# A change to a kernel

A Trainium2 kernel in raw Bass for eight cores. Each change is traced through the code before it is run; then its result is given, and at the end why.

## The kernel

This version passes the check below. Parts that the changes do not touch are left out, as marked.

~~~python
from contextlib import ExitStack
import concourse.bass as bass
from concourse import mybir
# ... lines 4 to 19 stand in the diff
    2: (("cur", "softmax"),),
    3: (("cur", "softmax"), ("first", "first_k_rows", 1)),
    4: (("cur", "softmax"), ("next", "load_x"), ("cur", "v", 0, 1)),
# ... lines 23 to 38 left out
SCHEDULE = {
    0: (("prev", "values", 0, 3), ("cur", "softmax"), ("prev", "values", 3, 4), ("prev", "gate_heads", 0, 3),
        ("prev", "move_h"), ("prev", "gate_heads", 3, 4), ("next", "load_x"), ("cur", "v", 0, 1), ("next", "gray")),
# ... lines 42 to 49 left out
    8: (("prev", "add_project"), ("next", "q", 1, 3), ("cur", "softmax"), ("prev", "norm2"), ("next", "q", 3, 4)),
    9: (("cur", "softmax"), ("next", "k", 0, 1), ("next", "sum_q"), ("next", "root_q", 1, 2)),
    10: (("next", "root_q", 0, 1), ("cur", "softmax"), ("next", "k", 1, 4)),
    11: (("cur", "softmax"), ("next", "sum_k"), ("prev", "xn2_t"), ("next", "root_k", 0, 1)),
    12: (("cur", "softmax"), ("prev", "add_b2"), ("prev", "ffn_up", 0, 1), ("next", "dots1", 0, 8),
        ("next", "root_k", 1, 2), ("next", "dots1", 8, 16)),
    13: (("cur", "softmax"), ("next", "k_rows"), ("next", "dots0", 0, 4), ("prev", "ffn_up", 1, 2),
        ("next", "dots0", 4, 8)),
    14: (("cur", "softmax"), ("prev", "ffn_up", 2, 4)),
    15: (("prev", "ffn_down", 0, 2), ("cur", "softmax"), ("prev", "add_output")),
}
LAST_SCHEDULE = {
    0: (("prev", "values", 0, 1), ("prev", "gate_heads", 0, 1), ("prev", "values", 1, 2),
        ("prev", "gate_heads", 1, 2), ("cur", "softmax"), ("prev", "values", 2, 4), ("cur", "v", 0, 1)),
    1: (("prev", "gate_heads", 2, 3), ("cur", "softmax")),
    2: (("cur", "softmax"), ("prev", "move_h"), ("prev", "gate_heads", 3, 4)),
# ... lines 66 to 68 left out
    6: (("cur", "softmax"), ("prev", "project")),
    7: (("prev", "add_project"), ("cur", "softmax")),
    8: (("cur", "v", 4, 5), ("cur", "softmax")),
    9: (("cur", "softmax"),),
# ... lines 73 to 79 stand in the diff
}
OWN_STEPS = ("own_values", "own_project", "own_norm", "own_xn_t", "own_b2", "own_up", "own_down")
FIRST_STEPS = (("first_edges", 0), ("first_moments", 0), ("first_edges", 1), ("first_moments", 1), ("first_norm", 0),
# ... lines 83 to 89 left out
    def __call__(self, sem, events=1):
        self.seen[sem.name] = (sem, self.seen.get(sem.name, (sem, 0))[1] + events)
        return self.seen[sem.name][1]
    def peek(self, sem, events=1):
# ... lines 94 to 99 left out
def vit_layer(nc, x, scharr, Wq, Wk, Wv, W_pre, W_post, mem_k, mem_v, head_scale, Wg, bg, Wo, w1, b1, w2, b2, out):
    B, C, N, D = x.shape
    H, MEM, DH = mem_k.shape
    HD = H * DH
    KT = D // P
    TT = N // P
    FT = HD // P
    WF = w1.shape[1] // P
    J = MEM + N
    R = P // H
    NB = N // R
    NP = NB // 2
    J0 = MEM + P
    I1 = P - R
    REST = J - 2 * P
    assert H * R == P and TT == 2 and KT == 2 and 2 * DH == P and WF == FT == 8 and 0 < REST <= R
    def cols(b):
        return MEM + R * (b + 1)
    ORDER = [p for n in range(NP // 2) for p in (NP - 1 - n, n)]
    LAST_ORDER = ORDER[:5] + [6, 4, 7, 2, 5, 3, 9, 11, 8, 10, 12]
    assert NP == 16 and sorted(LAST_ORDER) == sorted(ORDER)
    FIRST_ORDER = [2, 6, 4, 3, 0, 5, 1, 15, 13, 14, 11, 12, 9, 10, 8, 7]
    assert sorted(FIRST_ORDER) == sorted(ORDER) and FIRST_ORDER[-1] == ORDER[-1] and LAST_ORDER[:AHEAD + 2] == ORDER[:AHEAD + 2]
    def later(s, n, order):
        return ((s + n) % NP, order if s + n < NP else ORDER)
    def before(s, order):
        return (s - 1, order) if s else (NP - 1, ORDER)
    def new_tile(s, order):
        return all((p < NP // 2) != (order[s] < NP // 2) for p in order[:s])
# ... lines 129 to 134 stand in the diff
            return "all", 0, 0
        drop = n - TOPK
        low = drop // 8 + 1
        return ("low", low, drop % 8) if low < 8 else ("top", TOPK // 8, 7)
    with ExitStack() as ctx:
        def sb(name, shape):
            return ctx.enter_context(nc.sbuf_tensor(name, shape, F32))
        def sem(name):
            return ctx.enter_context(nc.semaphore(name))
# ... lines 144 to 153 left out
        post_mix = sb("post_mix", [P, P])
        table_warm = sb("table_warm", [P, 1])
        future = sb("future", [P, R])
        half_sel = sb("half_sel", [P, 2])
        power = sb("power", [P, 1])
        x_in = sb("x_in", [P, C, TT, D])
# ... lines 160 to 165 left out
        xn = sb("xn", [P, TT, D])
# ... lines 167 to 177 left out
        scores = sb("scores", [P, 4, 2, J])
        probs = sb("probs", [P, 2, 2, J])
        work = sb("work", [P, 2, J])
        mix_n = sb("mix_n", [P, 2, 2, P])
# ... lines 182 to 184 left out
        stats = sb("stats", [P, TT, 6])
        mv = sb("mv", [P, 2, TT, 2])
        rstd = sb("rstd", [P, 2, TT])
# ... lines 188 to 204 stand in the diff
        roots = {"q": root_q, "k": root_k}
        v_rest = edge_hi[0:REST, :]
        pt_rest = edge_lo[0:REST].rearrange("p a b c -> p (a b c)")[:, 0:H * R].rearrange("p (h r) -> p h r", h=H)
        banks = [ctx.enter_context(nc.psum_tensor(f"bank{i}", [P, 512], F32)) for i in range(4)]
        score_ps = [ctx.enter_context(nc.psum_tensor(f"score_ps{i}", [P, 512], F32)) for i in range(2)]
        pt_ps = [ctx.enter_context(nc.psum_tensor(f"pt_ps{i}", [P, 512], F32)) for i in range(2)]
# ... lines 211 to 222 left out
        gray_halo = sem("gray_halo")
        const_pe = sem("const_pe")
        const_act = sem("const_act")
# ... lines 226 to 235 stand in the diff
        first_x_here = sem("first_x_here")
        first_gray = sem("first_gray")
        x_here = sem("x_here")
# ... lines 239 to 265 left out
        by_row_here = [sem(f"by_row_here{i}") for i in range(2)]
        by_row_scaled = [sem(f"by_row_scaled{i}") for i in range(2)]
        by_row_free = [sem(f"by_row_free{i}") for i in range(2)]
# ... lines 269 to 276 stand in the diff
        pt_full = [sem(f"pt_full{k}") for k in range(2)]
        pt_free = [sem(f"pt_free{k}") for k in range(2)]
        block = ctx.enter_context(nc.Block())
        ONE_BANK = ("project", "xn_t", "xn2_t", "sum_q", "sum_k", "k_rows", "own_project", "own_xn_t", "own_down")
        TWO_BANKS = ("first_edges", "own_values", "own_up")
        CHUNKS = ("values", "v", "gate", "edges", "q", "k", "dots1", "dots0", "ffn_up")
        HALF_BANK = ("first_q", "first_k")
        TILE_BANK = ("mem_k", "first_xn_t", "first_sum_q", "first_sum_k", "first_k_rows")
        def units(whose, step, *part):
            if step in ONE_BANK or step == "ffn_down" and part[0] == 0:
                return [step]
            if step in TWO_BANKS:
                return [f"{step}.{n}" if whose == "own" else f"{step}.{part[0]}.{n}" for n in range(2)]
# ... lines 290 to 294 left out
        def rotate(steps, among=(0, 1, 2, 3)):
            names = [u for step in steps for u in units(*step)]
            return {u: among[n % len(among)] for n, u in enumerate(names)}
# ... lines 298 to 304 left out
        def run(eng, settle, prologue, background, core, after=None):
# ... lines 306 to 334 left out
        def _(sp):
            tally = Tally(sp)
            def prologue():
# ... lines 338 to 365 left out
                for dst, src in ((wg_sb, Wg), (w1_sb, w1)):
                    sp.dma_start(dst[:], src.rearrange("(k p) n -> p k n", p=P)).then_inc(loaded_pe, 16)
                sp.dma_start(w2_sb[:], w2.rearrange("(k p) n -> p k n", p=P)).then_inc(loaded_pe, 16)
            def regroup(s, order):
# ... lines 370 to 375 left out
                for k in range(2):
                    b = 2 * p + k
                    src = dots0 if b < NB // 2 else dots1
                    i0 = R * (b % (NB // 2))
                    sp.dma_start(by_row[:, r, k, 0:n], src[i0:i0 + R, :, 0:n]).then_inc(by_row_here[r], 16)
# ... lines 381 to 398 left out
        def _(pool):
            tally = Tally(pool)
            def chain(ins):
                ins.then_inc(pool_step, 1)
# ... lines 403 to 436 left out
            def constants():
# ... lines 438 to 451 left out
                for e in range(2):
                    chain(pool.tensor_scalar(dots0[mem, 0, DH * e:DH * e + DH], dots1[mem, 5 + e, 0:DH], total[mem, 0, 1:2], 1.0,
                                             ALU.mult, ALU.mult))
                pool.sem_inc(const_pe, 1)
                pool.sem_inc(const_act, 1)
            def normalise_prepare(w, t0=0, t1=TT):
                pool.wait_ge(mv_ready, tally(mv_ready, t1 - t0))
                rs, sh = rstd[:, w, t0:t1], shift[:, w, t0:t1]
                chain(pool.tensor_scalar(rs, mv[:, w, t0:t1, 1], LN_EPS, 1.0, ALU.add, ALU.mult))
                chain(pool.tensor_tensor(rs, rs, power[:].to_broadcast([P, t1 - t0]), ALU.pow))
                chain(pool.tensor_tensor(sh, mv[:, w, t0:t1, 0], rs, ALU.mult))
                chain(pool.tensor_scalar(sh, sh, -1.0, 1.0, ALU.mult, ALU.mult))
                pool.sem_inc(rstd_ready, 1)
            def inverse_root(norms):
                chain(pool.tensor_scalar(norms, norms, NORM_EPS * NORM_EPS, 1.0, ALU.max, ALU.mult))
                chain(pool.tensor_tensor(norms, norms, power[:].to_broadcast([P, H]), ALU.pow))
            def spread_root(t):
                inverse_root(root_k[:, t])
                chain(pool.tensor_scalar(k_spread[:, t].rearrange("p (r h) -> p r h", h=H),
                                         root_k[:, t].unsqueeze(1).to_broadcast([P, R, H]), 1.0, 1.0, ALU.mult, ALU.mult))
            def mask_future(s, order):
                pool.wait_ge(scores_copied, tally(scores_copied))
# ... lines 474 to 480 stand in the diff
                if s == 0 or order is FIRST_ORDER and new_tile(s, order):
                    pool.wait_ge(k_rows_ready, tally(k_rows_ready))
                pool.wait_ge(by_row_here[r], tally(by_row_here[r], 32))
                keys = by_row[:, r, :, MEM:n]
                ins = pool.tensor_tensor(keys, keys, k_rows[:, 0:n - MEM].unsqueeze(1).to_broadcast([P, 2, n - MEM]), ALU.mult)
                if s < NP - 1:
                    ins.then_inc(by_row_scaled[r], 1)
                    return
                chain(ins)
                pool.sem_inc(by_row_scaled[r], 1)
                pool.sem_inc(k_rows_free, 1)
            def core(s, order, first, last):
                if s is None:
                    scale_rows(0, order)
                    for n in range(AHEAD):
                        scale_rows(n + 1, order)
                        mask_future(n, order)
# ... lines 498 to 505 stand in the diff
                    rs = rstd[:, 0, lo:lo + 1]
                    chain(pool.tensor_scalar(rs, mv[:, 0, lo, 1:2], LN_EPS, 1.0, ALU.add, ALU.mult))
                    chain(pool.tensor_tensor(rs, rs, power[:], ALU.pow))
                    pool.sem_inc(rstd_tile, 1)
                if step == "own_norm" and lo == 0:
# ... lines 511 to 519 left out
                if step == "scale_wo":
                    pool.wait_ge(loaded_wo, tally(loaded_wo, 16))
                    for f in range(FT):
                        chain(pool.tensor_scalar(wo_sb[:, f, :], wo_sb[:, f, :], head_scale_in[:, f:f + 1], 0.5, ALU.mult, ALU.mult))
                if step == "own_b2":
                    pool.wait_ge(xn2_done, tally(xn2_done))
                    chain(pool.tensor_tensor(h_new[:, lo], h_new[:, lo], b2_sb[:], ALU.add))
# ... lines 527 to 563 left out
        def _(pe):
# ... lines 565 to 587 left out
            def score_products(s, order):
# ... lines 589 to 592 left out
                for at, ks, n in score_parts(p):
                    mm = pe.matmul(score_ps[r][:, at:at + len(ks) * n], pre_mix[:], by_row[:, r, ks[0]:ks[-1] + 1, 0:n],
                                   start=True, stop=True)
                mm.then_inc(score_full[r], 1)
            def post_products(s, order):
                for k in range(2):
                    b = 2 * order[s] + k
                    n = cols(b)
                    pe.wait_ge(mix_ready, tally(mix_ready))
                    pe.wait_ge(pt_free[k], tally(pt_free[k]))
                    tiles = [(j, min(j + P, n)) for j in range(0, n, P)]
                    for t, (j0, j1) in enumerate(tiles):
                        last_mm = pe.matmul(pt_ps[k][0:j1 - j0, P * t:P * t + P], probs[:, s % 2, k, j0:j1], mix_n[:, s % 2, k, :],
                                            start=True, stop=True)
                    last_mm.then_inc(pt_full[k], 1)
            def core(s, order, first, last):
                if s is None:
                    for n in range(AHEAD):
# ... lines 611 to 617 stand in the diff
                if lo == 0:
                    for k in range(2):
                        pe.wait_ge(pt_free[k], tally.peek(pt_free[k]))
                    pe.wait_ge(mem_v_here, tally(mem_v_here, 16))
                for g in range(lo, hi):
                    u = f"values.{g}"
                    ps = take_bank(u)
                    for f in (2 * g, 2 * g + 1):
                        for n, (vals, pt, i0) in enumerate(((v_sb[:, 0], pt0, 0), (v_sb[:, 1], pt1, I1), (v_rest, pt_rest, N - R))):
# ... lines 627 to 631 left out
            def project():
# ... lines 633 to 635 left out
                for t in range(TT):
# ... lines 637 to 649 left out
            def sums_of_squares(u, of, tiles):
                ps = take_bank(u)
                for t in tiles:
                    for f in range(FT):
                        at = H * t + 2 * f
# ... lines 655 to 695 left out
            def background(step, i, lo=0, hi=1):
# ... lines 697 to 708 left out
                if step == "own_up":
                    copied("own_xn_t")
                    for n, full_sem in enumerate((pe_act, pe_dve)):
# ... lines 712 to 768 left out
                if step == "ffn_down":
# ... lines 770 to 778 left out
                    if hi == TT:
                        mm.then_inc(pe_dve[BANK["ffn_down"]], 1)
# ... lines 781 to 826 left out
                if step == "first_k_rows":
                    pe.wait_ge(k_root_ready, tally(k_root_ready))
                    u = f"{step}.{lo}"
                    pe.transpose(take_bank(u)[:, 0:P], k_spread[:, lo, :], ident[:]).then_inc(pe_act[BANK[u]], 1)
                if step == "k_rows":
                    pe.wait_ge(k_root_ready, tally(k_root_ready))
                    ps = take_bank(step)
                    for t in range(TT):
                        mm = pe.transpose(ps[:, P * t:P * t + P], k_spread[:, t, :], ident[:])
                    mm.then_inc(pe_act[BANK[step]], 1)
                if step == "dots0":
                    for u in range(lo, hi):
                        copied(f"first_k.0.{u // 4}" if i is None else f"k.{u // 2}")
                        h = 4 * (u // 2) + u % 2
                        dots(f"first_dots0.{u}" if i is None else f"dots0.{u}", 0, [h, h + 2], J0)
            run(pe, tally.settle, prologue, background, core, lambda: post_products(NP - 1, LAST_ORDER))
        @block.scalar
        def _(act):
            tally = Tally(act)
            at = {}
# ... lines 847 to 849 left out
            def both(ins, u, ready):
                ins.then_inc(act_step, 1)
                act.wait_ge(act_step, tally(act_step))
                act.sem_inc(bank_free[BANK[u]], 1)
                act.sem_inc(ready, 1)
            def free(ins, u):
                ins.then_inc(bank_free[BANK[u]], 1)
# ... lines 857 to 863 stand in the diff
                act.activation(table_warm[:], table_warm[:], ACT.Exp)
            def constants():
                act.wait_ge(const_act, tally(const_act))
                ps = full("mem_k.0")
                for e in range(2):
                    rows = slice(DH * e, DH * e + DH)
                    src = ps[rows, 0:H * MEM].rearrange("p (f e m) -> p f e m", e=2, m=MEM)[:, :, e, :]
# ... lines 871 to 900 stand in the diff
                    n = cols(b)
                    act.wait_ge(pt_full[k], tally(pt_full[k]))
                    for t, j0 in enumerate(range(0, n, P)):
                        m = min(P, n - j0)
                        src = pt_ps[k][0:m, P * t:P * t + P].rearrange("p (r h) -> p h r", h=H)
                        dst = (pt0[0:m, :, R * b:R * b + R], pt1[0:m, :, R * b - I1:R * b - I1 + R] if b >= NB // 2 - 1 else None,
                               pt_rest)[t]
                        ins = act.copy(dst, src)
                    ins.then_inc(pt_free[k], 1)
            def core(s, order, first, last):
# ... lines 911 to 923 stand in the diff
                act.wait_ge(rstd_ready, tally(rstd_ready))
                for t in range(TT):
                    act.activation(xn[:, t], src[:, t], ACT.Identity, bias=shift[:, w, t:t + 1], scale=rstd[:, w, t:t + 1]
                                   ).then_inc(xn_ready, 1)
            def background(step, i, lo=0, hi=1):
                if step == "own_norm" and lo == 0:
                    act.wait_ge(rstd_ready, tally(rstd_ready))
                    act.activation(xn[:, lo], h_new[:, lo], ACT.Identity, bias=shift[:, 0, lo:lo + 1], scale=rstd[:, 0, lo:lo + 1]
# ... lines 932 to 934 left out
                if step == "first_edges":
                    for k, dst in enumerate((h_new, h_mid)):
                        u = f"{step}.{lo}.{k}"
                        ins = act.activation(dst[:, lo], full(u)[:, 0:D], ACT.Abs, scale=0.5)
                        both(ins, u, abs_ready) if k == 1 else free(ins, u)
                if step == "first_xn_t":
                    u = f"{step}.{lo}"
                    free(act.copy(xn_t[:, :, MEM + P * lo:MEM + P * lo + P], full(u)[:, 0:KT * P].rearrange("p (c n) -> p c n", c=KT)), u)
                if step in ("first_q", "first_k"):
                    toks = slice(P * lo, P * lo + P)
                    fs = slice(FT // 2 * hi, FT // 2 * (hi + 1))
                    dst = q_t if step == "first_q" else k_t[:, :, MEM:J]
                    u = f"{step}.{lo}.{hi}"
                    ps = full(u)[:].rearrange("p (f n) -> p f n", n=P)
                    act.copy(dst[:, fs, toks], ps)
                    free(act.activation(squares[step[-1]][:, fs, toks], ps, ACT.Square), u)
                if step in ("first_sum_q", "first_sum_k"):
                    u = f"{step}.{lo}"
                    both(act.copy(roots[step[-1]][:, lo], full(u)[:, H * lo:H * lo + H]), u, sums_ready)
                if step == "first_k_rows":
                    u = f"{step}.{lo}"
                    both(act.copy(k_rows[:, P * lo:P * lo + P], full(u)[:, 0:P]), u, k_rows_ready)
                if step == "own_xn_t":
                    ps = full(step)
                    both(act.copy(xn_t[:, :, P * lo:P * lo + P], ps[:, 0:KT * P].rearrange("p (c n) -> p c n", c=KT)), step, xn2_done)
                if step == "own_up":
                    u = "own_up.0"
                    ps = full(u)
                    for f in range(WF // 2):
                        ins = act.activation(q_t[:, f, P * lo:P * lo + P], ps[:, P * f:P * f + P], ACT.Relu, bias=b1_sb[:, f:f + 1])
                    free(ins, u)
                if step == "load_x":
# ... lines 967 to 975 stand in the diff
                    for h in range(lo, hi):
                        u = f"first_dots1.{h}" if i is None else f"dots1.{h}"
                        ps = full(u)
                        ins = act.mul(dots1[:, h, :], ps[:, 0:J], root_q[:, 1, h:h + 1])
                        both(ins, u, dots_ready) if h == H - 1 else free(ins, u)
                if step == "dots0":
                    for n in range(lo, hi):
                        u = f"first_dots0.{n}" if i is None else f"dots0.{n}"
                        ps = full(u)
                        h = 4 * (n // 2) + n % 2
                        for e in range(2):
                            ins = act.mul(dots0[:, h + 2 * e, :], ps[:, J0 * e:J0 * e + J0], root_q[:, 0, h + 2 * e:h + 2 * e + 1])
                        both(ins, u, dots_ready) if n == 7 else free(ins, u)
                if step == "k_rows":
                    ps = full(step)
                    act.wait_ge(k_rows_free, tally(k_rows_free))
                    both(act.copy(k_rows[:], ps[:, 0:N]), step, k_rows_ready)
                if step == "v":
                    for n in range(lo, hi):
# ... lines 995 to 997 left out
                        if n == 4:
                            for g in range(4):
                                ins = act.copy(v_rest[:, HD // 4 * g:HD // 4 * (g + 1)], ps[32 * g:32 * g + REST, 0:HD // 4])
                            free(ins, u)
                            continue
                        ins = act.copy(v_sb[:, jt, 512 * half:512 * half + 512], ps[:])
# ... lines 1004 to 1006 left out
                        ins.then_inc(act_step, 1)
# ... lines 1008 to 1011 left out
                if step == "gate":
                    for n in range(lo, hi):
                        u = f"gate.{n}"
                        ps = full(u)
                        for e in range(2):
                            f = 2 * n + e
                            ins = act.activation(gate_t[:, f, :], ps[:, N * e:N * e + N], ACT.Tanh,
                                                 bias=half_bg[:, f:f + 1], scale=0.5)
# ... lines 1020 to 1027 left out
                if step == "edges":
                    if lo == 0:
                        act.wait_ge(h_kept, tally(h_kept))
                    for k, dst in ((0, h_new[:]), (1, abs_v))[lo:hi]:
                        u = f"edges.{k}"
                        ps = full(u)
                        ins = act.activation(dst, halves(ps), ACT.Abs, scale=0.5)
                        both(ins, u, abs_ready) if k == 1 else free(ins, u)
                if step == "ffn_up":
                    for n in range(lo, hi):
                        u = f"ffn_up.{n}"
                        ps = full(u)
                        for e in range(2):
                            f = 2 * n + e
                            ins = act.activation(wide[:, f, :], ps[:, N * e:N * e + N], ACT.Relu, bias=b1_sb[:, f:f + 1])
# ... lines 1043 to 1047 left out
                if step in ("q", "k"):
                    dst = q_t if step == "q" else k_t[:, :, MEM:J]
# ... lines 1050 to 1058 left out
            act.wait_ge(out_stored, tally(out_stored, 16 * (1 + TT)))
        @block.vector
        def _(dve):
# ... lines 1062 to 1065 left out
            def make_first_gray():
                dve.wait_ge(first_x_here, tally(first_x_here, 16))
                inner = gray[:, :, 1:D + 1]
                dve.tensor_scalar(inner, x_in[:, 0], GRAY[0], None, ALU.mult).then_inc(dve_step, 1)
# ... lines 1070 to 1077 left out
            def prologue():
                dve.wait_ge(loaded_filters, tally(loaded_filters, 16))
                dve.wait_ge(taps_ready, tally(taps_ready))
                for k in range(2):
                    for dy in range(3):
                        for dx in range(3):
                            tap = dots1[:, 3, 9 * k + 3 * dy + dx:9 * k + 3 * dy + dx + 1]
                            band = bands[:, k, dx, :]
                            if dy == 0:
                                ins = dve.tensor_scalar(band, dots1[:, dy, 0:P], tap, None, ALU.mult)
                            else:
                                ins = dve.scalar_tensor_tensor(out=band, in0=dots1[:, dy, 0:P], scalar=tap, in1=band,
                                                               op0=ALU.mult, op1=ALU.add)
                            ins.then_inc(dve_step, 1)
# ... lines 1092 to 1099 left out
            def memory_norms():
                dve.wait_ge(const_dve, tally(const_dve))
                mem = slice(0, H * MEM)
                dve.scalar_tensor_tensor(out=dots0[mem, 1, 0:DH], in0=dots1[mem, 5, 0:DH], scalar=1.0,
                                         in1=dots1[mem, 5, 0:DH], op0=ALU.mult, op1=ALU.mult,
                                         accum_out=total[mem, 0, 0:1]).then_inc(mv_ready, 1)
            def views(s, order):
                p = order[s]
                return ([plan(2 * p + k) for k in range(2)],
# ... lines 1109 to 1179 stand in the diff
                for t in range(TT):
                    dve.wait_ge(dve_step, tally(dve_step))
                    dve.bn_aggr(mv[:, w, t, :], stats[:, t, :]).then_inc(mv_ready, 1)
            def gate_heads(lo, hi):
                for g in range(lo, hi):
                    u = f"values.{g}"
                    ps = full(u)
                    fs = slice(2 * g, 2 * g + 2)
                    if g == 0:
                        dve.wait_ge(gates_ready, tally(gates_ready))
                    dve.scalar_tensor_tensor(out=heads_t[:, fs, :], in0=gate_t[:, fs, :], scalar=1.0,
                                             in1=ps[:].rearrange("p (f n) -> p f n", n=N), op0=ALU.add, op1=ALU.mult
                                             ).then_inc(bank_free[BANK[u]], 1)
            def background(step, i, lo=0, hi=1):
                own = slice(P * lo, P * lo + P)
                if hurried(step, lo):
                    dve.wait_ge(rstd_tile, tally(rstd_tile))
                    dve.tensor_scalar(xn[:, lo], h_new[:, lo], mv[:, 0, lo, 0:1], rstd[:, 0, lo:lo + 1], ALU.subtract, ALU.mult
# ... lines 1198 to 1208 left out
                if step == "own_project":
# ... lines 1210 to 1212 left out
                    dve.tensor_tensor(h_new[:, lo], h_cur[:, lo], ps[:, 0:D], ALU.add).then_inc(dve_step, 1)
# ... lines 1214 to 1218 left out
                if step == "own_up":
                    u = "own_up.1"
                    ps = full(u)
                    for f in range(WF // 2):
                        at = WF // 2 + f
                        ins = dve.tensor_scalar(q_t[:, at, own], ps[:, P * f:P * f + P], b1_sb[:, at:at + 1], 0.0, ALU.add, ALU.max)
                    ins.then_inc(bank_free[BANK[u]], 1)
                if step == "own_down":
                    ps = full(step)
                    dve.wait_ge(own_mid_ready, tally(own_mid_ready))
                    dve.tensor_tensor(h_new[:, lo], h_new[:, lo], ps[:, 0:D], ALU.add).then_inc(dve_step, 1)
# ... lines 1230 to 1234 left out
                if step == "add_project":
                    ps = full("project")
                    dve.wait_ge(h_moved, tally(h_moved))
                    dve.tensor_tensor(h_mid[:], h_mid[:], ps[:].rearrange("p (t d) -> p t d", t=TT), ALU.add).then_inc(dve_step, 1)
# ... lines 1239 to 1244 left out
                if step == "first_moments":
                    dve.wait_ge(abs_ready, tally(abs_ready))
                    dve.tensor_tensor(h_new[:, lo], h_new[:, lo], h_mid[:, lo], ALU.add).then_inc(dve_step, 1)
# ... lines 1248 to 1268 left out
def kernel(**inputs):
# ... lines 1270 to 1274 left out
    images, _, rows, width = inputs["x"].shape
# ... lines 1276 to 1292 left out
~~~

## The check

Each version is built for the chip and then run in the instruction-level simulator with its race detector on. The run must end, and the outputs must be finite and agree with the reference within bounds. A version can fail by a data race, a semaphore race, a deadlock, NaN or inf, wrong values, a read of memory that it has not written, or a refusal by the build. The simulator fills memory that was never written with NaN and refuses most reads of bytes that still belong to an earlier tile. The race detector takes semaphore waits and drains, with what follows from them, as order. Queue order serves between TensorE's matmuls and transposes, except in the row-tile case below; on another engine it does not order a compute instruction's write after an earlier compute instruction's read, whatever the distance. It also counts as data races, when nothing orders them, two engines on one PSUM bank and 32-partition quadrant, reads included; two matmuls from different row tiles of one tiling mode into one bank and quadrant; and two Pool instructions in which different Q7 cores both read or both write the same 16 partitions, the cores being counted from each operand's start partition. A wait on an engine's compute instruction covers its earlier compute instructions. Most reads of SBUF or PSUM bytes last written under another tensor's name are refused, padding included.

## Change 1, to the kernel above

~~~diff
--- before.py
+++ after.py
@@ -4,16 +4,19 @@
 F32 = mybir.dt.float32
 ALU = mybir.AluOpType
 ACT = mybir.ActivationFunctionType
+AXIS = mybir.AxisListType
 P = 128
 GRAY = (0.2989, 0.587, 0.114)
 LN_EPS = 1e-5
 NORM_EPS = 1e-12
 QK_SCALE = 10.0
 TOPK = 64
-MASKED = -1e30
+MASKED = -1e16
 AHEAD = 2
 WARM_UP = 10
 TAKEN = -3e38
+LOWEST = -3e38
+STEEP = 2.0 ** 70
 FIRST_SCHEDULE = {
     0: (("cur", "softmax"), ("first", "first_sum_k", 1), ("first", "dots1", 8, 16)),
     1: (("cur", "softmax"),),
@@ -73,7 +76,7 @@
     10: (("cur", "softmax"), ("prev", "norm2")),
     11: (("cur", "gate", 3, 4), ("own", "own_values", 0), ("prev", "xn2_t"), ("prev", "add_b2"), ("cur", "softmax")),
     12: (("cur", "softmax"), ("own", "own_project", 0)),
-    13: (("own", "own_norm", 0), ("cur", "softmax"), ("prev", "ffn_up", 0, 4), ("prev", "ffn_down", 0, 1)),
+    13: (("cur", "softmax"), ("own", "own_norm", 0), ("prev", "ffn_up", 0, 4), ("prev", "ffn_down", 0, 1)),
     14: (("cur", "softmax"), ("prev", "ffn_down", 1, 2), ("own", "own_xn_t", 0), ("prev", "add_output"),
         ("own", "own_b2", 0)),
     15: (("own", "own_up", 0), ("own", "own_down", 0), ("cur", "softmax")),
@@ -129,6 +132,16 @@
     def score_parts(p):
         n = cols(2 * p + 1)
         return [(0, (0, 1), n)] if 2 * n <= 512 else [(0, (0,), n - R), (n - R, (1,), n)]
+    def rounds(p):
+        return max(plan(2 * p + k)[1] for k in range(2))
+    def negated(p):
+        return any(plan(2 * p + k)[0] == "low" for k in range(2))
+    def mix_slot(s, order):
+        return s + 1 if s + 1 < NP and rounds(order[s + 1]) < 2 else s
+    def mixed_in(s, order):
+        return [n for n in (s - 1, s) if n >= 0 and mix_slot(n, order) == s]
+    def mixed_before(s, order):
+        return [(n, order) for n in mixed_in(s - 1, order)] if s else [(NP - 1, ORDER)]
     def plan(b):
         n = cols(b)
         if n <= TOPK:
@@ -188,17 +201,18 @@
         shift = sb("shift", [P, 2, TT])
         root_q = sb("root_q", [P, TT, H])
         root_k = sb("root_k", [P, TT, H])
-        k_spread = sb("k_spread", [P, TT, P])
         k_rows = sb("k_rows", [P, N])
-        top8 = sb("top8", [P, 2, 2, 8])
-        cut8 = sb("cut8", [P, 2, 8])
-        neg_max = sb("neg_max", [P, 2, 2])
+        top8 = sb("top8", [P, 4, 2, 8])
+        cut8 = sb("cut8", [P, 4, 2, 8])
+        neg_max = sb("neg_max", [P, 4, 2])
+        cut_bias = sb("cut_bias", [P, 4, 2])
         total = sb("total", [P, 2, 2])
         inv_total = sb("inv_total", [P, 2, 2])
         halo = edge_hi[32:35, 0:TT * D].rearrange("p (t d) -> p t d", t=TT)
         halo_w = edge_lo[32:35]
         warm = probs[:, 0].rearrange("p k j -> p (k j)")[:, 0:D]
         abs_v = wide[:, 0:2, :]
+        k_spread = x_in[:, 0, :, 0:P]
         squares = {"q": wide, "k": heads_t}
         mix_in = dots1[:, 7, 0:2 * H].rearrange("p (n h) -> p n h", h=H)
         head_scale_in = xn2_t[:, 0, 0:FT]
@@ -226,10 +240,11 @@
         const_dve = sem("const_dve")
         pool_step = sem("pool_step")
         act_step = sem("act_step")
+        below_ready = sem("below_ready")
+        kept_ready = sem("kept_ready")
         dve_step = sem("dve_step")
         block_step = [sem(f"block_step{k}") for k in range(2)]
         max_step = [sem(f"max_step{k}") for k in range(2)]
-        sum_step = sem("sum_step")
         pe_act = [sem(f"bank{i}_full_for_act") for i in range(4)]
         pe_dve = [sem(f"bank{i}_full_for_dve") for i in range(4)]
         bank_free = [sem(f"bank{i}_free") for i in range(4)]
@@ -269,8 +284,8 @@
         score_full = [sem(f"score_full{r}") for r in range(2)]
         score_free = [sem(f"score_free{k}") for k in range(2)]
         scores_ready = sem("scores_ready")
-        scores_free = sem("scores_free")
-        max_ready = sem("max_ready")
+        all_ready = sem("all_ready")
+        cut_ready = sem("cut_ready")
         exp_ready = sem("exp_ready")
         inv_ready = sem("inv_ready")
         mix_ready = sem("mix_ready")
@@ -474,7 +489,22 @@
                 for k in range(2):
                     n = cols(2 * order[s] + k)
                     own = scores[:, s % 4, k, n - R:n]
-                    pool.tensor_tensor(own, own, future[:], ALU.add).then_inc(scores_ready, 1)
+                    pool.tensor_tensor(own, own, future[:], ALU.subtract if negated(order[s]) else ALU.add).then_inc(scores_ready, 1)
+            def drop(s, order):
+                for k in range(2):
+                    kind = plan(2 * order[s] + k)[0]
+                    if kind == "all":
+                        continue
+                    n = cols(2 * order[s] + k)
+                    pool.wait_ge(below_ready, tally(below_ready))
+                    below = probs[:, s % 2, k, 0:n]
+                    pool.tensor_tensor(below, scores[:, s % 4, k, 0:n], below, ALU.add if kind == "low" else ALU.subtract
+                                       ).then_inc(kept_ready, 1)
+            def normalise_mix(s):
+                pool.wait_ge(inv_ready, tally(inv_ready))
+                for k in range(2):
+                    pool.tensor_scalar(mix_n[:, s % 2, k, :], post_mix[:], inv_total[:, s % 2, k:k + 1], 1.0, ALU.mult, ALU.mult
+                                       ).then_inc(mix_ready, 1)
             def scale_rows(s, order):
                 r = s % 2
                 n = cols(2 * order[s] + 1)
@@ -498,8 +528,11 @@
                     return
                 if s + AHEAD < NP or not last:
                     mask_future(*later(s, AHEAD, order))
+                drop(s, order)
                 if s + AHEAD + 1 < NP or not last:
                     scale_rows(*later(s, AHEAD + 1, order))
+                for n in mixed_in(s, order):
+                    normalise_mix(n)
             def background(step, i, lo=0, hi=1):
                 if hurried(step, lo):
                     pool.wait_ge(mv_ready, tally(mv_ready))
@@ -611,7 +644,8 @@
                         score_products(n, order)
                     return
                 if not (s == 0 and first):
-                    post_products(*before(s, order))
+                    for n in mixed_before(s, order):
+                        post_products(*n)
                 if s + AHEAD < NP or not last:
                     score_products(*later(s, AHEAD, order))
             def values(lo, hi):
@@ -857,7 +891,6 @@
             def halves(ps):
                 return ps[:].rearrange("p (e n) -> p e n", e=2)
             def prologue():
-                act.sem_inc(scores_free, 4)
                 act.sem_inc(out_stored, 16)
                 act.dma_start(x_in[:], x[0].rearrange("c (t p) d -> p c t d", p=P)).then_inc(first_x_here, 16)
                 act.wait_ge(table_ready, tally(table_ready))
@@ -871,30 +904,38 @@
                     ins = act.copy(k_t[rows, :, 0:MEM], src)
                 free(ins, "mem_k.0")
             def copy_scores(s, order):
-                act.wait_ge(scores_free, tally(scores_free))
                 r = s % 2
+                sign = -1.0 if negated(order[s]) else 1.0
                 act.wait_ge(score_full[r], tally(score_full[r]))
                 for at, ks, n in score_parts(order[s]):
-                    ins = act.copy(scores[:, s % 4, ks[0]:ks[-1] + 1, 0:n],
-                                   score_ps[r][:, at:at + len(ks) * n].rearrange("p (k n) -> p k n", n=n))
+                    ins = act.mul(scores[:, s % 4, ks[0]:ks[-1] + 1, 0:n],
+                                  score_ps[r][:, at:at + len(ks) * n].rearrange("p (k n) -> p k n", n=n), sign)
                 ins.then_inc(act_step, 1)
                 act.wait_ge(act_step, tally(act_step))
                 act.sem_inc(score_free[r], 1)
                 act.sem_inc(scores_copied, 1)
                 act.sem_inc(by_row_free[r], 1)
             def exponentials(s, order):
-                act.wait_ge(max_ready, tally(max_ready))
-                for k in range(2):
-                    b = 2 * order[s] + k
-                    n = cols(b)
-                    kind = plan(b)[0]
-                    act.activation(probs[:, s % 2, k, 0:n], scores[:, s % 4, k, 0:n], ACT.Exp,
-                                   bias=neg_max[:, s % 2, k:k + 1], scale=-1.0 if kind == "low" else 1.0,
-                                   accum_out=total[:, s % 2, k:k + 1] if kind == "all" else None).then_inc(exp_ready, 1)
-            def normalise_mix(s, order):
-                act.wait_ge(inv_ready, tally(inv_ready))
-                for k in range(2):
-                    act.mul(mix_n[:, s % 2, k, :], post_mix[:], inv_total[:, s % 2, k:k + 1]).then_inc(mix_ready, 1)
+                p = order[s]
+                kinds = [plan(2 * p + k) for k in range(2)]
+                sign = -1.0 if negated(p) else 1.0
+                views = [(scores[:, s % 4, k, 0:cols(2 * p + k)], probs[:, s % 2, k, 0:cols(2 * p + k)]) for k in range(2)]
+                whole = sum(kind == "all" for kind, _, _ in kinds)
+                if whole:
+                    act.wait_ge(all_ready, tally(all_ready, whole))
+                if whole < 2:
+                    act.wait_ge(cut_ready, tally(cut_ready))
+                for k, (src, dst) in enumerate(views):
+                    kind = kinds[k][0]
+                    if kind != "all":
+                        act.activation(dst, src, ACT.Relu, bias=cut_bias[:, s % 4, k:k + 1],
+                                       scale=STEEP if kind == "low" else -STEEP).then_inc(below_ready, 1)
+                for k, (src, dst) in enumerate(views):
+                    kind = kinds[k][0]
+                    if kind != "all":
+                        act.wait_ge(kept_ready, tally(kept_ready))
+                    act.activation(dst, src if kind == "all" else dst, ACT.Exp, bias=neg_max[:, s % 4, k:k + 1], scale=sign,
+                                   accum_out=total[:, s % 2, k:k + 1]).then_inc(exp_ready, 1)
             def copy_probs(s, order):
                 for k in range(2):
                     b = 2 * order[s] + k
@@ -911,13 +952,13 @@
                 if s is None:
                     for n in range(AHEAD):
                         copy_scores(n, order)
-                    exponentials(0, order)
                     return
                 if not (s == 0 and first):
-                    copy_probs(*before(s, order))
+                    for n in mixed_before(s, order):
+                        copy_probs(*n)
                 if s + AHEAD < NP or not last:
                     copy_scores(*later(s, AHEAD, order))
-                at["slot"], at["order"], at["more"] = s, order, s + 1 < NP or not last
+                at["slot"], at["order"] = s, order
                 if s == NP - 1:
                     tally.settle(*pt_full)
             def normalise(w, src):
@@ -967,9 +1008,7 @@
                     act.wait_ge(x_used, tally(x_used))
                     act.dma_start(x_in[:], x[i + 1].rearrange("c (t p) d -> p c t d", p=P)).then_inc(x_here, 16)
                 if step == "softmax":
-                    normalise_mix(at["slot"], at["order"])
-                    if at["more"]:
-                        exponentials(*later(at["slot"], 1, at["order"]))
+                    exponentials(at["slot"], at["order"])
                 if step in ("dots1", "dots0") and lo == 0:
                     act.wait_ge(q_root_ready, tally(q_root_ready))
                 if step == "dots1":
@@ -1109,71 +1148,76 @@
                         [scores[:, s % 4, k, 0:cols(2 * p + k)] for k in range(2)],
                         [work[:, k, 0:cols(2 * p + k)] for k in range(2)])
             def find_max(s, order):
+                plans, src, _ = views(s, order)
                 dve.wait_ge(scores_ready, tally(scores_ready, 2))
-                for k, src in enumerate(views(s, order)[1]):
-                    dve.max(top8[:, s % 2, k, :], src).then_inc(max_step[k], 1)
-            def give_max(s, order):
-                plans, src, _ = views(s, order)
                 for k in range(2):
-                    dve.wait_ge(max_step[k], tally(max_step[k]))
-                    if plans[k][0] == "low":
-                        dve.tensor_scalar(src[k], src[k], -1.0, None, ALU.mult).then_inc(max_step[k], 1)
-                for k in range(2):
-                    if plans[k][0] == "low":
-                        dve.wait_ge(max_step[k], tally(max_step[k]))
-                dve.tensor_scalar(neg_max[:, s % 2, :], top8[:, s % 2, :, 0], -1.0, None, ALU.mult).then_inc(max_ready, 1)
+                    if plans[k][0] == "top":
+                        dve.max(top8[:, s % 4, k, :], src[k]).then_inc(max_step[k], 1)
+                    elif negated(order[s]):
+                        dve.tensor_reduce(neg_max[:, s % 4, k:k + 1], src[k], AXIS.X, ALU.min
+                                          ).then_inc(max_step[k] if plans[k][0] == "low" else all_ready, 1)
+                    else:
+                        dve.tensor_reduce(neg_max[:, s % 4, k:k + 1], src[k], AXIS.X, ALU.max, negate=True).then_inc(all_ready, 1)
             def start_cut(s, order):
                 plans, src, wrk = views(s, order)
                 for k in range(2):
                     if plans[k][0] == "low":
-                        dve.max(cut8[:, k, :], src[k]).then_inc(block_step[k], 1)
+                        dve.max(cut8[:, s % 4, k, :], src[k]).then_inc(block_step[k], 1)
                     elif plans[k][0] == "top":
-                        dve.match_replace(wrk[k], top8[:, s % 2, k, :], src[k], TAKEN).then_inc(block_step[k], 1)
-            def find_cut(s, order):
+                        dve.wait_ge(max_step[k], tally(max_step[k]))
+                        dve.match_replace(wrk[k], top8[:, s % 4, k, :], src[k], TAKEN).then_inc(block_step[k], 1)
+            def find_cut(s, order, at_round, then):
                 plans, src, wrk = views(s, order)
                 for r in range(1, 8):
+                    if r == at_round:
+                        then()
                     for k in range(2):
                         if r < plans[k][1] and not (r == 1 and plans[k][0] == "top"):
                             dve.wait_ge(block_step[k], tally(block_step[k]))
-                            dve.match_replace(wrk[k], cut8[:, k, :], src[k] if r == 1 else wrk[k], TAKEN
+                            dve.match_replace(wrk[k], cut8[:, s % 4, k, :], src[k] if r == 1 else wrk[k], TAKEN
                                               ).then_inc(block_step[k], 1)
                     for k in range(2):
                         if r < plans[k][1]:
                             dve.wait_ge(block_step[k], tally(block_step[k]))
-                            dve.max(cut8[:, k, :], wrk[k]).then_inc(block_step[k], 1)
-            def cut_and_sum(s, order):
-                p = order[s]
+                            dve.max(cut8[:, s % 4, k, :], wrk[k]).then_inc(block_step[k], 1)
+            def give_cut(s, order):
+                plans = views(s, order)[0]
+                cut = [k for k in range(2) if plans[k][0] != "all"]
+                if not cut:
+                    return
+                kind, _, at = plans[cut[-1]]
+                assert all(plans[k][0] == kind and plans[k][2] == at for k in cut)
+                ks = slice(cut[0], 2)
+                for k in cut:
+                    dve.wait_ge(block_step[k], tally(block_step[k]))
+                    if kind == "low":
+                        dve.wait_ge(max_step[k], tally(max_step[k]))
+                if kind == "top":
+                    dve.tensor_scalar(neg_max[:, s % 4, ks], top8[:, s % 4, ks, 0], -1.0, None, ALU.mult)
+                dve.tensor_scalar(cut_bias[:, s % 4, ks], cut8[:, s % 4, ks, at], -STEEP if kind == "low" else STEEP, LOWEST,
+                                  ALU.mult, ALU.max).then_inc(cut_ready, 1)
+            def give_inverse(s):
                 dve.wait_ge(exp_ready, tally(exp_ready, 2))
-                for k in range(2):
-                    kind, rounds, at = plan(2 * p + k)
-                    n = cols(2 * p + k)
-                    if kind == "all":
-                        continue
-                    dve.wait_ge(block_step[k], tally(block_step[k]))
-                    pr = probs[:, s % 2, k, 0:n]
-                    dve.scalar_tensor_tensor(out=pr, in0=scores[:, s % 4, k, 0:n], scalar=cut8[:, k, at:at + 1], in1=pr,
-                                             op0=ALU.is_ge if kind == "top" else ALU.is_le, op1=ALU.mult,
-                                             accum_out=total[:, s % 2, k:k + 1]).then_inc(sum_step, 1)
-            def give_inverse(s, order):
-                summed = [k for k in range(2) if plan(2 * order[s] + k)[0] != "all"]
-                if summed:
-                    dve.wait_ge(sum_step, tally(sum_step, len(summed)))
                 dve.reciprocal(inv_total[:, s % 2, :], total[:, s % 2, :]).then_inc(inv_ready, 1)
-                dve.sem_inc(scores_free, 1)
             def core(s, order, first, last):
                 new = (0, order) if s is None else later(s, 1, order)
                 more = s is None or s + 1 < NP or not last
+                given = [] if s is None else mixed_in(s, order)
+                def give_inverses():
+                    for n in given:
+                        give_inverse(n)
                 if more:
                     find_max(*new)
                 if s is not None:
-                    cut_and_sum(s, order)
-                if more:
-                    give_max(*new)
-                    start_cut(*new)
-                if s is not None:
-                    give_inverse(s, order)
-                if more:
-                    find_cut(*new)
+                    give_cut(s, order)
+                if not more:
+                    give_inverses()
+                    return
+                start_cut(*new)
+                mid = min(4, rounds(new[1][new[0]]) - 1)
+                find_cut(*new, mid, give_inverses)
+                if mid < 1:
+                    give_inverses()
             def moments(w, src):
                 for t in range(TT):
                     dve.bn_stats(stats[:, t, :], src[:, t]).then_inc(dve_step, 1)
~~~

### Trace

1. The diff, hunk by hunk.
   - Constants: `MASKED` becomes -1e16; `LOWEST`, `STEEP = 2**70` and `AXIS` are new.
   - LAST slot 13 runs `softmax` before `own_norm`.
   - `rounds`, `negated`, `mix_slot`, `mixed_in` and `mixed_before` are new.
   - `k_spread` becomes a view of `x_in`; `top8`, `cut8` and `neg_max` get 4 slots; `cut_bias` is new.
   - Semaphores: `below_ready`, `kept_ready`, `all_ready` and `cut_ready` come in; `sum_step`, `scores_free` and `max_ready` go.
   - Pool: sign-dependent mask, `drop`, `normalise_mix`. PE and ACT: products and copies follow `mixed_before`.
   - ACT: signed score copy, Relu then Exp, now for slot s instead of s+1. DVE: new `find_max`, `give_cut`, and `give_inverse` inside `find_cut`.

2. Sizes. The asserts with the 1024-wide heads give H=16, R=8, NB=32, NP=16. The value of MEM is not printed, only 0<MEM<=8. With MEM=4: b<=6 is "all", b=7..13 is "low" with 1..7 rounds, b>=14 is "top". Pair 3 is (all, low), pairs 4–6 are low, pairs 7–15 top. The assert in `give_cut` holds, since position drop%8 is 4 for both blocks. MEM from 1 to 7 gives the same grouping. Only MEM=8 would make pair 6 mix low and top; the printed lines do not settle that value.

3. Arithmetic, low. Scores are stored as x=-s, and `future` is subtracted, so masked x is about 1e16. The cut is the (drop+1)-th largest x. Relu(STEEP·x - STEEP·cut) is 0 for x<=cut and huge above it. Both products are exact, as STEEP is a power of two. `drop` adds, and Exp with scale -1 gives 0. Could the masked value overflow? 1e16·1.18e21 is 1.2e37, below 3.4e38. A row with 7 masked entries and drop 4 has cut=1e16; its masked entries then survive the cut, but exp(-1e16) is 0. `neg_max` is min(x) = -max(s). No NaN arises.

4. Arithmetic, top. Relu(STEEP·(cut - s)) is subtracted, and Exp gives 0 for dropped entries. At least 117 entries are unmasked, so the 64th is real. The accumulator of Exp totals exactly the kept entries, for "all" too.

5. With `scores_free` gone, who protects `scores[(s+2)%4]`, last used by s-2? ACT core(s) runs `copy_probs` for `mixed_before(s)` first, and both values of `mix_slot(s-2)` are at most s-1. So `pt_full` of s-2 has been waited on; it follows `mix_ready`, `inv_ready` and `exp_ready` of s-2, which cover ACT's own reads. Pool's read is covered by `kept_ready`, DVE's by `cut_ready` or `all_ready`. The order exists.

6. `probs`, `total`, `inv_total` and `mix_n` have two slots. Exponentials(s) run after core(s), hence after `pt_full` of s-2: PE has read probs and `mix_n`, Pool has read `inv_total`, DVE has read `total`. Within a slot, Relu → `below_ready` → Pool in place → `kept_ready` → Exp is a full chain.

7. Four-slot buffers. `find_max(s+1)` overwrites `neg_max` of s-3. By then DVE has taken `exp_ready` of s-3, since inverses of s-2 and earlier lie in core(s-1) or before. The same chain covers `top8`, `cut8` and `cut_bias`. `work` has one slot, and `start_cut(s+1)` follows the `block_step` wait in `give_cut(s)`.

8. Counts. A low block increments `max_step[k]` once and waits in `give_cut`; a top block waits in `start_cut`. In core(s) `find_max(s+1)` increments ahead of the wait for s, but both increments come from DVE in order, so the wait's value names the right one. `block_step`: top has one match and seven match/max rounds ending in the `give_cut` wait; low with 7 rounds has r=1..6. `all_ready` counts 2 for p<=2 and 1 for p=3. All balance.

9. `then` in `find_cut`: mid is 4 for 8 rounds, 1 for 2, 0 or -1 for 1 or 0, and the tail calls it when mid<1. It is called once. ORDER has rounds<2 at s=1,3,5,7, so `mixed_in` is [] at 0, [0,1] at 1, [2,3] at 3, [8] at 8. `mixed_before(0)` names only 15; is 14 ever lost? Every order ends in 7 or 12, with 8 rounds, so `mix_slot(14)` is 14. Nothing is lost.

10. Two post products in one PE core: the second waits `pt_free[k]`, which ACT gives in the first `copy_probs`, in the same order. No cycle.

11. The tighter wait: DVE and Pool core(s) now stand until softmax(s) on ACT. Can an ACT step before softmax in the same slot need DVE or Pool background of that slot? LAST 13 `own_norm` would have, and it was moved. LAST 11: gate 3 and `xn2_t` need no DVE or Pool background of that slot. The units before `xn2_t` are gate.3 and two `own_values`, so its bank under a four-bank rotation is not one of theirs. LAST 15: `own_up.0` needs `own_xn_t` from slot 14; `own_up.1` and `own_down` concern DVE and PE after their cores. SCHEDULE 8: q.1 and q.2 come before softmax while `add_project` frees the project bank after DVE core(8); this closes only if fewer than four units separate project from q.2. Slots 1–7 of that table, most of FIRST and LAST 3–5 are left out, so this stays open.

12. Pool core(13) waits `k_rows_ready` in `scale_rows` for the next image. `drop(13)` stands before it, so ACT's softmax(13) completes and reaches `k_rows`. No cycle. In FIRST, core(4) needs `first_k_rows` 1, which is in slot 3.

13. `k_spread` on `x_in`: the spread at slots 11–12 follows the gray reads through the whole chain to the k sums. PE transposes, then ACT copies `k_rows` after their semaphore, and only later issues `load_x` from its own queue. FIRST has the same order (slot 3, then slot 4). The name is `x_in` for both. Space shrinks: 1024 bytes go and about 370 come.

14. Operands. Pool touches only SBUF; ACT reads PSUM scores and writes fp32. DVE `tensor_reduce` along X is along the free axis, which the Trainium skill allows. Whether the builder takes `negate=True` is not shown.

15. Weighing. The data chains close. The riskiest new access is `copy_scores` without `scores_free`, closed by the `act.wait_ge(pt_full[k], ...)` in `copy_probs`. What remains is a slot-order deadlock in rows that are not printed, against which the moved `own_norm` is evidence of care. The forecast is a pass.

Verdict before the run: it passes the check (chance of passing: 77 in 100).

### Result

The version passed the check. It also gave the right result on a Trainium2 chip.

## Why change 1 passed

A near version produced NaN or inf:

~~~text
NonfiniteError: dt.float32@scores_set+520:[[2080, 128], [1, 108]]_scaled_and_biased has 448 nonfinite elements, 3.2407407407407405%
~~~

From that version to this one:

~~~diff
--- before.py
+++ after.py
@@ -12,10 +12,10 @@
 QK_SCALE = 10.0
 TOPK = 64
-MASKED = -1e30
+MASKED = -1e16
 AHEAD = 2
 WARM_UP = 10
 TAKEN = -3e38
 LOWEST = -3e38
-STEEP = 2.0 ** 90
+STEEP = 2.0 ** 70
 FIRST_SCHEDULE = {
     0: (("cur", "softmax"), ("first", "first_sum_k", 1), ("first", "dots1", 8, 16)),
@@ -77,5 +77,5 @@
     11: (("cur", "gate", 3, 4), ("own", "own_values", 0), ("prev", "xn2_t"), ("prev", "add_b2"), ("cur", "softmax")),
     12: (("cur", "softmax"), ("own", "own_project", 0)),
-    13: (("own", "own_norm", 0), ("cur", "softmax"), ("prev", "ffn_up", 0, 4), ("prev", "ffn_down", 0, 1)),
+    13: (("cur", "softmax"), ("own", "own_norm", 0), ("prev", "ffn_up", 0, 4), ("prev", "ffn_down", 0, 1)),
     14: (("cur", "softmax"), ("prev", "ffn_down", 1, 2), ("own", "own_xn_t", 0), ("prev", "add_output"),
         ("own", "own_b2", 0)),
@@ -529,7 +529,7 @@
                 if s + AHEAD < NP or not last:
                     mask_future(*later(s, AHEAD, order))
+                drop(s, order)
                 if s + AHEAD + 1 < NP or not last:
                     scale_rows(*later(s, AHEAD + 1, order))
-                drop(s, order)
                 for n in mixed_in(s, order):
                     normalise_mix(n)
~~~

The easiest place to break is the new Relu on ACT, `scale=STEEP if kind == "low" else -STEEP`. It multiplies every score of a "low" or "top" block, masked ones included, before the bias is added. In fp32 the scaled and biased value must stay below about 3.4e38. `MASKED = -1e16` with `STEEP = 2.0 ** 70` gives 1.18e37, and `cut_bias`, a product with the same factor, stays finite too; the `LOWEST` clamp would catch only an overflow to the negative side.

The near version had -1e30 and `2.0 ** 90`: 1.24e57, infinite. Its message names the scaled and biased input. Row step 2080 is 8·J, so J = 260 and MEM = 4. Offset 520 is slot 1, k = 0, and `FIRST_ORDER[1]` is pair 6, block 12, with 4 + 8·13 = 108 columns, kind "low". The 448 bad elements equal 16 heads times the 28 masked entries of an 8 by 8 causal block, and 448/13824 is 3.24 %. So only masked entries overflowed.

At these values neither change alone is enough: 1e30·2^70 is 1.18e51 and 1e16·2^90 is 1.24e43, both too large (each alone not run). The moved `own_norm` and `drop` change the order of the work, not a value, so they do not make this fault. The deciding rule, fp32 range after scale and bias, comes from the code's constants and the message; the Trainium skill states the fp32 affine before the function.

The trace in hindsight. Step 3 decided it: it asks whether the masked value overflows and gets 1.2e37 against 3.4e38, the point the near run confirms. Step 15 ranks slot reuse as the riskiest access instead.

Step 8 is false: "seven match/max rounds". For a top block round 1 has only a max, so there are six match and max rounds, r = 2 to 7, with one match and one lone max before them: 14 increments, met by 13 waits in `find_cut` and one in `give_cut`. Step 2 gives position 4 as the reason for the assert, but that holds for "low" blocks only; for "top" blocks `plan` returns position 7, equal for both blocks too. Step 11 says too much of DVE: its core(s) waits for softmax(s) only where `mixed_in(s)` names s, and step 9 itself has it empty at 0.

The message settles step 2's doubt, MEM = 4. The pass settles, for the simulator, step 14's `negate=True` and the slot-order deadlock left open in step 11, which rested on schedule rows left out.

To carry over. When a masked score is fed to an activation with a large scale, multiply the mask constant by the scale, add the bias and compare the result with the fp32 limit, for each constant alone and for both together.
